# A change to a kernel

A Trainium2 kernel in raw Bass. Each change is traced through the code before it is run; then its result is given, and at the end why.

## The inputs

From the reference program:

~~~python
kernel_name = 'mk_flamingo_gated_d1_seqx_r4_bc7f53'
~~~

The reference program's inputs, by name, type and shape:

~~~text
x: float32 [64, 128, 256]
ctx_1024: float32 [64, 128, 256]
g_xattn: float32 [1]
g_ffn: float32 [1]
L0_xattn_Wq: float32 [256, 256]
L0_xattn_bq: float32 [256]
L0_xattn_Wk: float32 [256, 256]
L0_xattn_bk: float32 [256]
L0_xattn_Wv: float32 [256, 256]
L0_xattn_bv: float32 [256]
L0_xattn_Wo: float32 [256, 256]
L0_xattn_bo: float32 [256]
L0_ffn_w_g: float32 [8, 256]
L0_ffn_c_fc: float32 [8, 256, 1024]
L0_ffn_c_proj: float32 [8, 1024, 256]
~~~

## The kernel

This version passes the check below. Parts that the changes do not touch are left out, as marked.

~~~python
from contextlib import ExitStack
import concourse.bass as bass
from concourse import mybir
F32 = mybir.dt.float32
F32R = mybir.dt.float32r
F16 = mybir.dt.float16
BF16 = mybir.dt.bfloat16
I32 = mybir.dt.int32
ALU = mybir.AluOpType
ACT = mybir.ActivationFunctionType
AX = mybir.AxisListType.X
P = 128
B, S, D = 64, 128, 256
N = B * S
H, HD, W = 16, 16, 16
DC = D // P
GB = 4
GT = GB * S
NGROUP = B // GB
V4 = 4
QB = 32
KW = QB + W
SLOT = 64
KPAD = 16
KS = KPAD + S
EPS = 1e-5
E, TOPK, F = 8, 2, 1024
CAP = max(4, int(1.25 * N * TOPK / E))
NSLOT = E * CAP
ST = NSLOT // P
STE = CAP // P
MT = 512
MTE = CAP // MT
SUB = MT // P
FC = F // P
TRASH = P
SPARE = 2 * SUB
NEG = -1.0e30
C_ID, C_BAND, C_VM, C_TRI, C_ONE = 0, 128, 128 + 512, 128 + 512 + 4, 128 + 512 + 4 + 128
C_I128 = C_ONE + 128
C_I160 = C_I128 + 128
C_TOK = C_I160 + ST
C_E8 = C_TOK + TOPK * B
C_PB = C_E8 + E
C_END = C_PB + 1
def cnt(k, r, per=1):
    return k * (8 * per) + (r + 1) * per
def gcnt(k, r, per=1):
    return k * (2 * per) + (r // 4 + 1) * per
def build_kernel(nc, x, ctxT, gx, gf, wqT, bq, wkT, bk, wvT, bv, woP, bo, wgT, w1, w2, consts, out):
    ctx = ExitStack()
    with ctx:
        def sb(name, shape, dt=F32):
            return ctx.enter_context(nc.sbuf_tensor(name, shape, dt))
        def sem(name):
            return ctx.enter_context(nc.semaphore(name))
        xn_rows = nc.dram_tensor("xn_rows", [N + TRASH, D], F32, kind="Internal").ap()
        cst = sb("cst", [P, C_END])
        ident = cst[:, C_ID:C_ID + P]
        vmask = cst[:, C_VM:C_VM + V4]
        tok_id = cst[:, C_TOK:C_TOK + TOPK * B]
        e_iota = cst[:, C_E8:C_E8 + E]
        identb = sb("identb", [P, P], BF16)
        bandb = sb("bandb", [P, 512], BF16)
        gates = sb("gates", [P, 2])
        gtanh = sb("gtanh", [P, 2])
        logits = sb("logits", [P, B, E])
        att = ctx.enter_context(ExitStack())
        def sa(name, shape, dt=F32):
            return att.enter_context(nc.sbuf_tensor(name, shape, dt))
        def pa(name, shape, dt=F32):
            return att.enter_context(nc.psum_tensor(name, shape, dt))
        ps_g = pa("ps_g", [P, 2, 512])
        ps_s = pa("ps_s", [P, 2, 512])
        ps_p = pa("ps_p", [P, 2, 512])
# ... lines 76 to 115 left out
        eps_t = sa("eps_t", [P, GB])
        zrow = sa("zrow", [P, D])
        const_in, weights_in, bias_in = sem("const_in"), sem("weights_in"), sem("bias_in")
        init_dve, init_pool, init_act = sem("init_dve"), sem("init_pool"), sem("init_act")
# ... lines 120 to 134 left out
        xn2_out = [sem(f"xn2_out{i}") for i in range(2)]
        zero_out = sem("zero_out")
        var_done, var2_done = sem("var_done"), sem("var2_done")
        rstd_done, rstd2_done = sem("rstd_done"), sem("rstd2_done")
        x_g = x.rearrange("(g b s) d -> g s b d", b=GB, s=S)
        c_g = ctxT.rearrange("(c p) (g t) -> g p c t", p=P, t=GT)
        def isint(k):
            return isinstance(k, int)
        def valid(k, r, lag):
            return not isint(k) or (8 * k + r - lag >= 0 and 8 * k + r - lag < B)
        LAGS = 3
        def schedule(eng, step):
            for r in range(4):
                step(0, r)
            with eng.Fori(0, (NGROUP - 2) // 2) as k:
                for r in range(4, 12):
                    step(k, r)
            for r in range(4, 8 + LAGS):
                step((NGROUP - 2) // 2, r)
        def has_next(k, r):
            return not isint(k) or 8 * k + r < B - 4
        block = att.enter_context(nc.Block())
        @block.sync
        def _(sp):
            sp.dma_start(cst[:, :], consts).then_inc(const_in, 16)
            sp.dma_start(gates[:, 0:1], gx.rearrange("(a n) -> a n", a=1).broadcast_to([P, 1])).then_inc(bias_in, 16)
            sp.dma_start(gates[:, 1:2], gf.rearrange("(a n) -> a n", a=1).broadcast_to([P, 1])).then_inc(bias_in, 16)
            sp.dma_start(gbo[:, :], bo.rearrange("(a n) -> a n", a=1).broadcast_to([P, D])).then_inc(bias_in, 16)
            sp.dma_start(bqk[:, 0, :], bq).then_inc(bias_in, 16)
            sp.dma_start(bqk[:, 1, :], bk).then_inc(bias_in, 16)
            sp.dma_start(bv_raw[:, :], bv.rearrange("(a n) -> a n", a=1)).then_inc(bias_in, 16)
            sp.dma_start(xg[:, 0], x_g[0]).then_inc(x_in[0], 16)
            for n, w in enumerate((wqT, wkT, wvT)):
                sp.dma_start(w_raw[:, n], w.rearrange("(c p) n -> p c n", p=P)).then_inc(weights_in, 16)
            sp.dma_start(cg[:, 0], c_g[0]).then_inc(c_in[0], 16)
            sp.dma_start(wo_sb[:, :, :], woP).then_inc(weights_in, 16)
            sp.dma_start(wg_sb[:, :, :], wgT.rearrange("(c p) e -> p c e", p=P)).then_inc(weights_in, 16)
            sp.dma_start(xg[:, 1], x_g[1]).then_inc(x_in[1], 16)
            sp.dma_start(cg[:, 1], c_g[1]).then_inc(c_in[1], 16)
            sp.wait_ge(init_pool, 1)
            sp.dma_start(xn_rows[N:N + TRASH, :], zrow[:, :]).then_inc(zero_out, 16)
            sp.dma_start(out[N:N + TRASH, :], zrow[:, :]).then_inc(zero_out, 16)
            def shift_v(k, r):
                g = (r // 4) % 2
                sp.wait_ge(v_hi, gcnt(k, r))
                sp.wait_ge(v_lo, gcnt(k, r))
                sp.dma_start(vw[QB:P, g, 0], vw[0:P - QB, g, 1]).then_inc(v_shift[g], 16)
            sp.wait_ge(init_dve, 3)
            shift_v(0, 0)
            def step(k, r):
                g = (r // 4) % 2
                if r % 4 == 0 and (not isint(k) or 8 * k + r < B - 8):
                    nxt = (2 * k + r // 4 + 2) % NGROUP
                    sp.wait_ge(xn_done, gcnt(k, r))
                    sp.wait_ge(xb_done, gcnt(k, r))
                    sp.dma_start(xg[:, g], x_g[nxt]).then_inc(x_in[g], 16)
                    sp.wait_ge(c_hi, gcnt(k, r))
                    sp.wait_ge(c_lo, gcnt(k, r))
                    sp.dma_start(cg[:, g], c_g[nxt]).then_inc(c_in[g], 16)
                if valid(k, r, 2):
                    b = r % 2
                    row = (8 * k + r - 2) * S
                    sp.wait_ge(x1_done, cnt(k, r - 2))
                    sp.dma_start(out[bass.ds(row, S), :], x1[:, b]).then_inc(x1_out[b], 16)
                    sp.wait_ge(xn2_done, cnt(k, r - 2))
                    sp.dma_start(xn_rows[bass.ds(row, S), :], xn2[:, b]).then_inc(xn2_out[b], 16)
                if r % 4 == 3 and has_next(k, r):
                    shift_v(k, r + 4)
            schedule(sp, step)
            for b in range(2):
                sp.wait_ge(x1_out[b], 16 * (B // 2))
                sp.wait_ge(xn2_out[b], 16 * (B // 2))
            sp.wait_ge(zero_out, 32)
            for g in range(2):
                sp.wait_ge(x_in[g], 16 * 8)
                sp.wait_ge(c_in[g], 16 * 8)
        @block.gpsimd
        def _(pool):
            pool.memset(zrow[:, :], 0.0).then_inc(init_pool, 1)
            pool.memset(mhalf[:, :], -0.5)
            pool.memset(eps_t[:, :], EPS)
            pool.memset(es[:, :, :, :], 0.0).then_inc(init_pool, 1)
            pool.wait_ge(init_act, 1)
            pool.wait_ge(bias_in, 16 * 6)
            pool.tensor_scalar(gbo[:, :], gbo[:, :], gtanh[:, 0:1], None, ALU.mult).then_inc(init_pool, 1)
            pool.wait_ge(init_pool, 3)
            def split_c(k, r):
                g = (r // 4) % 2
                pool.wait_ge(c_hi, gcnt(k, r))
                pool.tensor_tensor(c_hl[:, 1], cg[:, g], c_hl[:, 0].bitcast(F32), ALU.subtract).then_inc(c_lo, 1)
            def add_xb(k, r):
                g = (r // 4) % 2
                pool.wait_ge(x_in[g], 16 * (k + r // 8 + 1))
                pool.tensor_tensor(xb[:, g], xg[:, g], gbo[:, :].unsqueeze(1).to_broadcast([P, GB, D]), ALU.add).then_inc(xb_done, 1)
            def rstd_in(k, r):
                pool.wait_ge(dve_ln, gcnt(k, r, 2))
                pool.tensor_tensor(var_e[:, :], mv[:, :, 1], eps_t[:, :], ALU.add).then_inc(var_done, 1)
                pool.wait_ge(var_done, gcnt(k, r))
                pool.tensor_tensor(rstd[:, :], var_e[:, :], mhalf[:, 0:GB], ALU.pow).then_inc(rstd_done, 1)
            rstd_in(0, 0)
            split_c(0, 0)
            add_xb(0, 0)
            rstd_in(0, 4)
            def step(k, r):
                if has_next(k, r):
                    if r % 4 == 0:
                        split_c(k, r + 4)
                    if r % 4 == 2:
                        if not isint(k) or r >= 4:
                            pool.wait_ge(x1_done, cnt(k, r - 3))
                        add_xb(k, r + 4)
                if valid(k, r, 2):
                    pool.wait_ge(st2_done, cnt(k, r - 2, 2))
                    pool.tensor_tensor(var_e2[:, :], mv2[:, 1:2], eps_t[:, 0:1], ALU.add).then_inc(var2_done, 1)
                    pool.wait_ge(var2_done, cnt(k, r - 2))
                    pool.tensor_tensor(rstd2[:, :], var_e2[:, :], mhalf[:, 0:1], ALU.pow).then_inc(rstd2_done, 1)
                if r % 4 == 3 and has_next(k, r) and (not isint(k) or 8 * k + r < B - 8):
                    rstd_in(k, r + 5)
            schedule(pool, step)
        @block.scalar
        def _(act):
            act.wait_ge(bias_in, 16 * 6)
            act.activation(gtanh[:, :], gates[:, :], ACT.Tanh).then_inc(init_act, 1)
            act.wait_ge(weights_in, 16 * 5)
            act.activation(w_hl[:, :, 0], w_raw[:, :], ACT.Copy).then_inc(init_act, 1)
            act.activation(bv_hl[:, 0], bv_raw[:, :], ACT.Copy).then_inc(init_act, 1)
            def prep(k, r, part):
                g = (r // 4) % 2
                if part == 0:
                    act.wait_ge(c_in[g], 16 * (k + r // 8 + 1))
                    if not isint(k) or r >= 4:
                        act.wait_ge(v_ps, gcnt(k, r - 4))
                    act.activation(c_hl[:, 0], cg[:, g], ACT.Copy).then_inc(c_hi, 1)
                    act.wait_ge(xT_ps, gcnt(k, r))
                    act.activation(xT_hl[:, 0], ps_g[:, :, :], ACT.Copy).then_inc(xT_hi, 1)
                if part == 1:
                    act.wait_ge(q_ps, gcnt(k, r))
                    if not isint(k) or r >= 4:
                        act.wait_ge(qd_done, gcnt(k, r - 4))
                    for c in range(DC):
                        i = act.activation(q_hl[:, 0, c], ps_g[:, c], ACT.Identity, bias=bqk[:, 0, c:c + 1])
                    i.then_inc(q_hi, 1)
                if part == 2:
                    act.wait_ge(k_ps, gcnt(k, r))
                    if k_first(k, r):
                        act.wait_ge(init_dve, 3)
                    for c in range(DC):
                        i = act.activation(kT[:, g, 0, c, :, KPAD:KS], ps_g[:, c].rearrange("p (b s) -> p b s", b=GB),
                                           ACT.Identity, bias=bqk[:, 1, c:c + 1])
                    i.then_inc(k_hi, 1)
                if part == 3:
                    act.wait_ge(v_ps, gcnt(k, r))
                    act.activation(vw[:, g, 1, 0], ps_g[:, :, :].rearrange("p a (b d) -> p (a b) d", d=D), ACT.Copy).then_inc(v_hi, 1)
            def k_first(k, r):
                return isint(k) and k == 0 and r < 8
            for part in range(4):
                prep(0, 0, part)
            def step(k, r):
                if valid(k, r, 0):
                    act.wait_ge(s_sub, cnt(k, r))
                    win = es[:, r % 2, :, SLOT - KW:SLOT]
                    act.activation(win, win, ACT.Exp, scale=HD ** -0.5).then_inc(e_done, 1)
                if valid(k, r, 1):
                    act.wait_ge(pT_ps, cnt(k, r - 1))
                    act.activation(pT[:, 0], ps_p[:, :, :].rearrange("p a (b n) -> p (a b) n", n=P), ACT.Copy).then_inc(pT_hi, 1)
                if valid(k, r, 2):
                    act.wait_ge(oT_ps, cnt(k, r - 2))
                    act.activation(oT[:, :, :, :], ps_o[0:64, :].rearrange("p (q v s) -> p v q s", q=4, v=V4), ACT.Copy).then_inc(oT_done, 1)
                if valid(k, r, 3):
                    act.wait_ge(x2T_ps, cnt(k, r - 3))
                    act.activation(x2T[:, :, :], ps_m[:, D:2 * D].rearrange("p (c n) -> p c n", c=DC), ACT.Copy).then_inc(x2T_done, 1)
                if has_next(k, r):
                    prep(k, r + 4, r % 4)
            schedule(act, step)
        @block.tensor
        def _(pe):
            def prep(k, r, part):
                g = (r // 4) % 2
                if part == 0:
                    pe.wait_ge(xn_done, gcnt(k, r))
                    if not isint(k) or r >= 4:
                        pe.wait_ge(v_hi, gcnt(k, r - 4))
                        pe.wait_ge(v_lo, gcnt(k, r - 4))
# ... lines 318 to 358 left out
            def scores(k, r):
                g, b = (r // 4) % 2, r % 4
                if b == 0:
                    pe.wait_ge(qd_done, gcnt(k, r))
                    pe.wait_ge(k_hi, gcnt(k, r))
                    pe.wait_ge(k_lo, gcnt(k, r))
                if not isint(k) or r >= 1:
                    pe.wait_ge(s_sub, cnt(k, r - 1))
                if not isint(k) or r >= 2:
                    pe.wait_ge(rinv_done, cnt(k, r - 2))
                if not isint(k) or r >= 4:
                    pe.wait_ge(lg_done, cnt(k, r - 4))
                for half in range(2):
                    rows = slice(64 * half, 64 * half + 64)
                    bank = ps_s[:, half].rearrange("p (n s) -> p n s", s=SLOT)
                    pe.matmul(bank[:, :, 0:KW], identb[:, :], bandb[:, :].rearrange("p (n s) -> p n s", s=SLOT)[:, :, 0:KW],
                              start=True, stop=False)
                    for par in range(2):
                        for c in range(DC):
                            for j in range(2):
                                qb = 2 * j + par
                                for a, w in ((0, 0), (0, 1), (1, 0)):
                                    blk = b * 4 + qb
                                    i = pe.matmul(bank[:, par * 4 + c * 2 + j, 0:KW], qd[rows, g, a, c, blk].rearrange("p v s -> p (v s)"),
                                                  kT[rows, g, w, c, b, qb * QB:qb * QB + KW],
                                                  start=False, stop=(par == 1 and c == 1 and j == 1 and a == 1))
                i.then_inc(s_ps, 1)
            def turn_p(k, r):
                pe.wait_ge(e_done, cnt(k, r))
                if not isint(k) or r >= 1:
                    pe.wait_ge(o_done, cnt(k, r - 1))
                for n in range(8):
                    i = pe.transpose(ps_p[:, n // 4, (n % 4) * P:(n % 4 + 1) * P],
                                     es[:, r % 2, 2 * n:2 * n + 2].rearrange("p a s -> p (a s)"), ident)
                i.then_inc(pT_ps, 1)
            def turn_o(k, r):
                o = osb[:, :, :].rearrange("p (j a h c) d -> p j a (h c d)", j=2, h=2, a=2)
                for qb in range(4):
                    i = pe.transpose(ps_o[0:64, qb * P:(qb + 1) * P], o[:, qb // 2, qb % 2], ident)
                i.then_inc(oT_ps, 1)
# ... lines 399 to 421 left out
            def project_o(k, r):
                pe.wait_ge(oT_done, cnt(k, r))
                if not isint(k) or r >= 1:
                    pe.wait_ge(x2T_done, cnt(k, r - 1))
                for v in range(V4):
                    i = pe.matmul(ps_m[:, 0:D], oT[:, v].rearrange("p q s -> p (q s)"), wo_sb[:, v], start=(v == 0), stop=(v == V4 - 1))
                i.then_inc(y_ps, 1)
            def turn_x2(k, r):
                for c in range(DC):
                    i = pe.transpose(ps_m[:, D + c * P:D + (c + 1) * P], xn2[:, r % 2, c * P:(c + 1) * P], ident)
                i.then_inc(x2T_ps, 1)
            def route(k, r):
                pe.wait_ge(x2T_done, cnt(k, r))
                if not isint(k) or r >= 1:
                    pe.wait_ge(lg_done, cnt(k, r - 1))
                for c in range(DC):
                    i = pe.matmul(ps_s[:, 0, SLOT - E:SLOT], x2T[:, c], wg_sb[:, c], start=(c == 0), stop=(c == DC - 1))
                i.then_inc(lg_ps, 1)
# ... lines 440 to 463 left out
        def _(dve):
# ... lines 465 to 470 left out
            dve.tensor_copy(identb[:, :], ident)
            dve.tensor_copy(bandb[:, :], cst[:, C_BAND:C_BAND + 512]).then_inc(init_dve, 1)
            dve.wait_ge(init_act, 3)
            dve.tensor_tensor(w_hl[:, :, 1], w_raw[:, :], w_hl[:, :, 0].bitcast(F32), ALU.subtract).then_inc(init_dve, 1)
            dve.tensor_tensor(bv_hl[:, 1], bv_raw[:, :], bv_hl[:, 0].bitcast(F32), ALU.subtract).then_inc(init_dve, 1)
            def norm_in(k, r):
                g = (r // 4) % 2
                dve.wait_ge(x_in[g], 16 * (k + r // 8 + 1))
                for b in range(GB):
                    i = dve.bn_stats(stat[:, b], xg[:, g, b])
                i.then_inc(dve_ln, 1)
            def aggregate_in(k, r):
                for b in range(GB):
                    i = dve.bn_aggr(mv[:, b], stat[:, b])
                i.then_inc(dve_ln, 1)
            def norm_out(k, r):
                g = (r // 4) % 2
                dve.wait_ge(rstd_done, gcnt(k, r))
                if not isint(k) or r >= 4:
                    dve.wait_ge(xT_ps, gcnt(k, r - 4))
                for b in range(GB):
                    i = dve.tensor_scalar(xn[:, b], xg[:, g, b], mv[:, b, 0:1], rstd[:, b:b + 1], ALU.subtract, ALU.mult)
                i.then_inc(xn_done, 1)
            def prep(k, r, part):
                g = (r // 4) % 2
                if part == 0:
                    norm_out(k, r)
                    dve.wait_ge(xT_hi, gcnt(k, r))
                    dve.tensor_tensor(xT_hl[:, 1], ps_g[:, :, :], xT_hl[:, 0].bitcast(F32), ALU.subtract).then_inc(xT_lo, 1)
                if part == 1:
                    dve.wait_ge(q_hi, gcnt(k, r))
                    for c in range(DC):
                        i = dve.scalar_tensor_tensor(out=q_hl[:, 1, c], in0=ps_g[:, c], scalar=bqk[:, 0, c:c + 1], in1=q_hl[:, 0, c],
                                                     op0=ALU.add, op1=ALU.subtract)
                    i.then_inc(q_lo, 1)
                    dve.wait_ge(q_lo, gcnt(k, r))
                    for v in range(V4):
                        i = dve.tensor_scalar(qd[:, g, :, :, :, v].rearrange("p a c n s -> p (a c n) s"), q_hl[:, :, :, :].rearrange("p a c (n s) -> p (a c n) s", s=QB),
                                              vmask[:, v:v + 1], None, ALU.mult)
                    i.then_inc(qd_done, 1)
                if part == 2:
                    dve.wait_ge(k_hi, gcnt(k, r))
                    for c in range(DC):
                        i = dve.scalar_tensor_tensor(out=kT[:, g, 1, c, :, KPAD:KS], in0=ps_g[:, c].rearrange("p (b s) -> p b s", b=GB),
                                                     scalar=bqk[:, 1, c:c + 1], in1=kT[:, g, 0, c, :, KPAD:KS],
                                                     op0=ALU.add, op1=ALU.subtract)
                    i.then_inc(k_lo, 1)
                if part == 3:
                    dve.wait_ge(v_hi, gcnt(k, r))
                    dve.tensor_tensor(vw[:, g, 1, 1], ps_g[:, :, :].rearrange("p a (b d) -> p (a b) d", d=D), vw[:, g, 1, 0],
                                      ALU.subtract).then_inc(v_lo, 1)
            norm_in(0, 0)
            dve.wait_ge(dve_ln, 1)
# ... lines 524 to 529 left out
            def soft(k, r):
                sc = ps_s[:, :, :].rearrange("p a (n s) -> p (a n) s", s=SLOT)[:, :, 0:KW]
                dve.wait_ge(s_ps, cnt(k, r))
                dve.tensor_reduce(mx[:, :], sc, AX, ALU.max).then_inc(mx_done, 1)
                dve.wait_ge(mx_done, cnt(k, r))
                if r >= 2 or not isint(k):
                    dve.wait_ge(pT_ps, cnt(k, r - 2))
                else:
                    dve.wait_ge(init_pool, 3)
                dve.tensor_tensor(es[:, r % 2, :, SLOT - KW:SLOT], sc, mx[:, :].unsqueeze(2).to_broadcast([P, 16, KW]),
                                  ALU.subtract).then_inc(s_sub, 1)
            def low_p(k, r):
                dve.wait_ge(pT_hi, cnt(k, r))
                dve.tensor_tensor(pT[:, 1], ps_p[:, :, :].rearrange("p a (b n) -> p (a b) n", n=P), pT[:, 0], ALU.subtract).then_inc(pT_lo, 1)
            def take_o(k, r):
                dve.wait_ge(o_ps, cnt(k, r))
                if not isint(k) or r >= 1:
                    dve.wait_ge(o_done, cnt(k, r - 1))
                dve.reciprocal(rinv[:, :, :], ps_s[:, :, :].rearrange("p j (n s) -> p j n s", s=SLOT)[:, :, :, KW]).then_inc(rinv_done, 1)
                dve.wait_ge(rinv_done, cnt(k, r))
                if not isint(k) or r >= 1:
                    dve.wait_ge(oT_ps, cnt(k, r - 1))
                o = ps_p[:, :, :].rearrange("p a (n d) -> p (a n) d", d=64)
                for v in range(V4):
                    rows = slice(32 * v, 32 * v + 32)
                    i = dve.tensor_tensor(osb[rows], o[rows, :, v * HD:(v + 1) * HD],
                                          rinv[rows].rearrange("p j n -> p (j n)").unsqueeze(2).to_broadcast([32, 16, HD]), ALU.mult)
                i.then_inc(o_done, 1)
            def residual(k, r):
                b, g = r % 2, (r // 4) % 2
                dve.wait_ge(y_ps, cnt(k, r))
                dve.wait_ge(xb_done, gcnt(k, r))
                if not isint(k) or r >= 2:
                    dve.wait_ge(x1_out[b], 16 * (4 * k + r // 2))
                dve.scalar_tensor_tensor(out=x1[:, b], in0=ps_m[:, 0:D], scalar=gtanh[:, 0:1], in1=xb[:, g, r % 4],
                                         op0=ALU.mult, op1=ALU.add).then_inc(x1_done, 1)
                dve.wait_ge(x1_done, cnt(k, r))
                dve.bn_stats(stat2[:, :], x1[:, b]).then_inc(st2_done, 1)
            def aggregate2(k, r):
                dve.bn_aggr(mv2[:, :], stat2[:, :]).then_inc(st2_done, 1)
            def norm2(k, r):
                b = r % 2
                dve.wait_ge(rstd2_done, cnt(k, r))
                if not isint(k) or r >= 2:
                    dve.wait_ge(xn2_out[b], 16 * (4 * k + r // 2))
                    dve.wait_ge(x2T_ps, cnt(k, r - 2))
                dve.tensor_scalar(xn2[:, b], x1[:, b], mv2[:, 0:1], rstd2[:, 0:1], ALU.subtract, ALU.mult).then_inc(xn2_done, 1)
            def keep_logits(k, r):
                dve.wait_ge(lg_ps, cnt(k, r))
                dve.tensor_copy(logits[:, bass.ds(8 * k + r, 1)].rearrange("p a e -> p (a e)"), ps_s[:, 0, SLOT - E:SLOT]).then_inc(lg_done, 1)
            def step(k, r):
# ... lines 581 to 593 left out
                if valid(k, r, 3):
                    keep_logits(k, r - 3)
                ahead = r % 4 == 3 and has_next(k, r) and (not isint(k) or 8 * k + r < B - 8)
                if ahead:
                    norm_in(k, r + 5)
# ... lines 599 to 605 left out
        att.close()
        route_and_experts(nc, ctx, cst, gtanh, logits, xn_rows, w1, w2, out)
def route_and_experts(nc, ctx, cst, gtanh, logits, xn_rows, w1, w2, out):
    def sb(name, shape, dt=F32):
        return ctx.enter_context(nc.sbuf_tensor(name, shape, dt))
    def sem(name):
        return ctx.enter_context(nc.semaphore(name))
    ident = cst[:, C_ID:C_ID + P]
    KT = TOPK * B
    idx_all = sb("idx_all", [P, ST + SPARE], I32)
    p_all = sb("p_all", [P, ST + SPARE])
    w_raw = sb("we_raw", [P, 2, DC * F])
    w_hl = sb("we_hl", [P, 2, 2, 2, DC * F], F32R)
    NPIECE = 8
    PIECE = 2 * DC * F // NPIECE
# ... lines 621 to 623 left out
    def load_weights(sp, e):
        sp.dma_start(w_raw[:, 0].rearrange("p (c f) -> p c f", c=DC), w1_e[e]).then_inc(raw_in, 16)
        sp.dma_start(w_raw[:, 1].rearrange("p (c d) -> p c d", c=FC), w2_e[e]).then_inc(raw_in, 16)
    def piece(t, n):
        return t.rearrange("p l n -> p (l n)")[:, n * PIECE:(n + 1) * PIECE]
    def split_hi(act, buf, n):
        return act.activation(piece(w_hl[:, buf, 0], n), piece(w_raw[:, :], n), ACT.Copy)
    def split_lo(eng, buf, n):
        return eng.tensor_tensor(piece(w_hl[:, buf, 1], n), piece(w_raw[:, :], n), piece(w_hl[:, buf, 0], n).bitcast(F32), ALU.subtract)
    with ExitStack() as rt:
        def sr(name, shape, dt=F32):
            return rt.enter_context(nc.sbuf_tensor(name, shape, dt))
# ... lines 636 to 642 left out
        prob = sr("prob", [P, TOPK, B])
        tot = sr("tot", [P, KT, E])
        sc = [sr(f"scan{i}", [P, KT, E]) for i in range(2)]
        rank = sr("rank", [P, KT])
        valid_t = sr("valid_t", [P, KT])
        slot_f = sr("slot_f", [P, KT])
        slot_i, hi_i, lo_i = sr("slot_i", [P, KT], I32), sr("hi_i", [P, KT], I32), sr("lo_i", [P, KT], I32)
        hi_f, lo_f = sr("hi_f", [P, KT]), sr("lo_f", [P, KT])
        tokv, pval = sr("tokv", [P, KT]), sr("pval", [P, KT])
        NB = 4
        at_row = sr("at_row", [P, NB, P])
        at_col = sr("at_col", [P, NB, 2 * ST])
        ps_pre = rt.enter_context(nc.psum_tensor("ps_pre", [P, 2, 512], F32))
        ps_tot = rt.enter_context(nc.psum_tensor("ps_tot", [P, 2, 512], F32))
        ps_tab = rt.enter_context(nc.psum_tensor("ps_tab", [P, 512], F32))
# ... lines 658 to 660 left out
        def bc(ap):
            return ap.unsqueeze(2).to_broadcast([P, B, E])
        block = rt.enter_context(nc.Block())
        @block.sync
        def _(sp):
            load_weights(sp, 0)
        @block.gpsimd
        def _(pool):
            for n in range(NPIECE):
                pool.wait_ge(w_hi, n + 1)
                split_lo(pool, 0, n).then_inc(w_lo, 1)
        @block.scalar
        def _(act):
            act.wait_ge(raw_in, 32)
            for n in range(NPIECE):
                split_hi(act, 0, n).then_inc(w_hi, 1)
            act.wait_ge(dlt_done, 1)
            act.activation(ex[:, :], dlt[:, :], ACT.Exp).then_inc(exp_done, 1)
        @block.vector
        def _(dve):
            count = [0]
            def then(ins):
                count[0] += 1
                ins.then_inc(seq, 1)
                dve.wait_ge(seq, count[0])
            iota = cst[:, C_E8:C_E8 + E].unsqueeze(1).to_broadcast([P, B, E])
            then(dve.tensor_scalar(io8[:, :], cst[:, C_E8:C_E8 + E], float(E), None, ALU.add))
            src = logits[:, :, :]
            for k in range(TOPK):
                then(dve.tensor_reduce(top[:, k], src, AX, ALU.max))
                then(dve.tensor_tensor(tmp[:, :, :], src, bc(top[:, k]), ALU.is_equal))
                then(dve.scalar_tensor_tensor(out=tmp[:, :, :], in0=tmp[:, :, :], scalar=-float(E),
                                              in1=io8[:, :].unsqueeze(1).to_broadcast([P, B, E]), op0=ALU.mult, op1=ALU.add))
                then(dve.tensor_reduce(eid[:, k], tmp[:, :, :], AX, ALU.min))
                then(dve.tensor_tensor(oh[:, k], iota, bc(eid[:, k]), ALU.is_equal))
                if k == 0:
                    then(dve.scalar_tensor_tensor(out=lg2[:, :, :], in0=oh[:, 0], scalar=-3.0e38, in1=src, op0=ALU.mult, op1=ALU.add))
                    src = lg2[:, :, :]
            dve.tensor_tensor(dlt[:, :], top[:, 1], top[:, 0], ALU.subtract).then_inc(dlt_done, 1)
            dve.wait_ge(exp_done, 1)
            then(dve.tensor_scalar(den[:, :], ex[:, :], 1.0, None, ALU.add))
            then(dve.reciprocal(inv[:, :], den[:, :]))
            then(dve.tensor_scalar(prob[:, 0], inv[:, :], gtanh[:, 1:2], None, ALU.mult))
            then(dve.tensor_tensor(prob[:, 1], prob[:, 0], ex[:, :], ALU.mult))
            dve.wait_ge(sums_ps, 1)
            then(dve.tensor_copy(tot[:, :, :].rearrange("p t e -> p (t e)"), ps_tot[:, :, :].rearrange("p a b -> p (a b)")))
            a, d = tot, 1
            n = 0
            while d < KT:
                b = sc[n % 2]
                dve.tensor_copy(b[:, 0:d], a[:, 0:d])
                then(dve.tensor_tensor(b[:, d:KT], a[:, d:KT], a[:, 0:KT - d], ALU.add))
                a, d, n = b, 2 * d, n + 1
            b = sc[n % 2]
            then(dve.tensor_tensor(b[:, :, :], a[:, :, :], tot[:, :, :], ALU.subtract))
            flat = b[:, :, :].rearrange("p t e -> p (t e)")
            then(dve.tensor_tensor(flat, ps_pre[:, :, :].rearrange("p a b -> p (a b)"), flat, ALU.add))
            then(dve.tensor_tensor(b[:, :, :], b[:, :, :], oh[:, :, :, :].rearrange("p k t e -> p (k t) e"), ALU.mult))
            then(dve.tensor_reduce(rank[:, :], b[:, :, :], AX, ALU.add))
            then(dve.tensor_scalar(valid_t[:, :], rank[:, :], float(CAP), None, ALU.is_lt))
            then(dve.scalar_tensor_tensor(out=slot_f[:, :], in0=eid[:, :, :].rearrange("p k t -> p (k t)"), scalar=float(CAP), in1=rank[:, :],
                                          op0=ALU.mult, op1=ALU.add))
            then(dve.tensor_copy(slot_i[:, :], slot_f[:, :]))
            dve.tensor_scalar(hi_i[:, :], slot_i[:, :], 7, None, ALU.arith_shift_right)
            then(dve.tensor_scalar(lo_i[:, :], slot_i[:, :], P - 1, None, ALU.bitwise_and))
            dve.tensor_copy(hi_f[:, :], hi_i[:, :])
            then(dve.tensor_copy(lo_f[:, :], lo_i[:, :]))
            then(dve.scalar_tensor_tensor(out=hi_f[:, :], in0=hi_f[:, :], scalar=1.0, in1=valid_t[:, :], op0=ALU.add, op1=ALU.mult))
            dve.tensor_scalar(hi_f[:, :], hi_f[:, :], -1.0, None, ALU.add)
            dve.tensor_tensor(tokv[:, :], cst[:, C_TOK:C_TOK + KT], lo_f[:, :], ALU.subtract)
            then(dve.tensor_tensor(pval[:, :], prob[:, :, :].rearrange("p k t -> p (k t)"), valid_t[:, :], ALU.mult))
            def hot(t, j):
                dve.tensor_scalar(at_row[:, j], cst[:, C_I128:C_I128 + P], lo_f[:, bass.ds(t, 1)], None, ALU.is_equal)
                dve.tensor_scalar(at_col[:, j, 0:ST], cst[:, C_I160:C_I160 + ST], hi_f[:, bass.ds(t, 1)], tokv[:, bass.ds(t, 1)],
                                  ALU.is_equal, ALU.mult)
                dve.tensor_scalar(at_col[:, j, ST:2 * ST], cst[:, C_I160:C_I160 + ST], hi_f[:, bass.ds(t, 1)], pval[:, bass.ds(t, 1)],
                                  ALU.is_equal, ALU.mult).then_inc(hot_done, 1)
            for j in range(NB):
                hot(j, j)
            with dve.Fori(1, KT // NB) as q:
                for j in range(NB):
                    dve.wait_ge(hot_used, NB * q - NB + j + 1)
                    hot(NB * q + j, j)
            dve.wait_ge(table_ps, 1)
            dve.tensor_copy(p_all[:, 0:ST], ps_tab[:, ST:2 * ST])
            dve.memset(p_all[:, ST:ST + SPARE], 0.0)
            dve.tensor_scalar(idx_all[:, 0:ST], ps_tab[:, 0:ST], cst[:, C_PB:C_PB + 1], None, ALU.add)
            dve.tensor_copy(idx_all[:, ST:ST + SPARE], cst[:, C_PB:C_PB + 1].to_broadcast([P, SPARE]))
        @block.tensor
        def _(pe):
            pe.wait_ge(dlt_done, 1)
            for k in range(TOPK):
                rows = oh[:, k].rearrange("p t e -> p (t e)")
                pe.matmul(ps_pre[:, k], cst[:, C_TRI:C_TRI + P], rows, start=True, stop=True)
                i = pe.matmul(ps_tot[:, k], cst[:, C_ONE:C_ONE + P], rows, start=True, stop=True)
            i.then_inc(sums_ps, 1)
            def place(n, j, first, last):
                pe.wait_ge(hot_done, n)
                return pe.matmul(ps_tab[:, 0:2 * ST], at_row[:, j], at_col[:, j], start=first, stop=last)
            for j in range(NB):
                place(j + 1, j, j == 0, False).then_inc(hot_used, 1)
            with pe.Fori(1, KT // NB - 1) as q:
                for j in range(NB):
                    place(NB * q + j + 1, j, False, False).then_inc(hot_used, 1)
            for j in range(NB):
                i = place(KT - NB + j + 1, j, False, j == NB - 1)
            i.then_inc(table_ps, 1)
    RM = 2 * MTE
    idx_st = sb("idx_st", [P, RM, SUB], I32)
    p_st = sb("p_st", [P, RM, SUB])
    rows_in = sb("rows_in", [P, 2, SUB, D])
    xT = sb("xe_T", [P, 2, 2, DC, MT], F32R)
    r_sb = sb("r_sb", [P, 2, MT])
    sq_sb = sb("sq_sb", [P, 2, MT])
    HR = 4
    h_hl = sb("h_hl", [P, HR, 2, MT], F32R)
    y_sb = sb("y_sb", [P, 2, SUB, D])
    ps_x = ctx.enter_context(nc.psum_tensor("pe_x", [P, DC, 512], F32))
    ps_h = ctx.enter_context(nc.psum_tensor("pe_h", [P, 2, 512], F32))
    ps_y = ctx.enter_context(nc.psum_tensor("pe_y", [P, SUB, 512], F32))
    gate_t = sb("gate_t", [P, 3])
    staged, gate_done = sem("staged"), sem("gate_done")
    g_in = [sem(f"g_in{i}") for i in range(2)]
    xe_ps, xe_hi, xe_lo = sem("xe_ps"), sem("xe_hi"), sem("xe_lo")
    h_ps, relu_done, sq_done, h_hi, h_lo, g2_done = sem("h_ps"), sem("relu_done"), sem("sq_done"), sem("h_hi"), sem("h_lo"), sem("g2_done")
    ye_ps, ye_sb, y_out = sem("ye_ps"), sem("ye_sb"), sem("y_out")
    X0 = 1
    GATES = 5 * RM + 1
    def mc(k, r):
        return k * RM + (r + 1)
    def nch(k, r, f):
        return k * (RM * FC) + (r * FC + f + 1)
    block = ctx.enter_context(nc.Block())
    @block.sync
    def _(sp):
        with sp.Fori(0, E // 2) as k:
            for h in range(2):
                sp.wait_ge(w_hi, (2 * k + h + 1) * NPIECE)
                sp.wait_ge(w_lo, (2 * k + h + 1) * NPIECE)
                load_weights(sp, (2 * k + h + 1) % E)
        sp.wait_ge(raw_in, 32 * (E + 1))
    @block.gpsimd
    def _(pool):
        def gate(k, r, n):
            pool.wait_ge(gate_done, k * GATES + (5 * r + n + 1))
            pool.tensor_tensor(gate_t[:, 0:1], ident[:, 0:1], ident[:, 0:1], ALU.add).then_inc(gate_done, 1)
        def gather(k, r, first=False):
            b = r % 2
            pool.wait_ge(staged, mc(k, r))
            if not first:
                pool.wait_ge(xe_ps, X0 + mc(k, r) - 2)
                gate(k, r - 1, 0)
            for s in range(SUB):
                pool.indirect_dma_start(rows_in[:, b, s], None, xn_rows,
                                        bass.IndirectOffsetOnAxis(ap=idx_st[:, r % RM, s:s + 1], axis=0)).then_inc(g_in[b], 16)
        def scatter(k, r):
            for s in range(SUB):
                pool.wait_ge(ye_sb, X0 + 4 * mc(k, r) - 3 + s)
                if r > 0 or s > 0:
                    pool.wait_ge(y_out, 64 * mc(k, r) - 64 + 16 * s)
                gate(k, r, s + 1)
                pool.indirect_dma_start(out, bass.IndirectOffsetOnAxis(ap=idx_st[:, r % RM, s:s + 1], axis=0),
                                        y_sb[:, r % 2, s], None, compute_op=ALU.add).then_inc(y_out, 16)
        pool.tensor_tensor(gate_t[:, 0:1], ident[:, 0:1], ident[:, 0:1], ALU.add).then_inc(gate_done, 1)
        gather(0, 0, True)
        with pool.Fori(0, E // 2) as k:
            for r in range(RM):
                gather(k, r + 1)
                if r % MTE in (1, 2):
                    for n in range(4):
                        m = (r % MTE - 1) * 4 + n
                        pool.wait_ge(w_hi, (2 * k + r // MTE + 1) * NPIECE + m + 1)
                        split_lo(pool, 1 - r // MTE, m).then_inc(w_lo, 1)
                scatter(k, r)
            pool.wait_ge(y_out, 64 * mc(k, RM - 1))
            gate(k, RM, 0)
        pool.wait_ge(y_out, 16 * ST)
        pool.wait_ge(g_in[0], 64 * (NSLOT // MT // 2 + 1))
        pool.wait_ge(g_in[1], 64 * (NSLOT // MT // 2))
    @block.scalar
    def _(act):
        def x_hi(k, r):
            act.wait_ge(xe_ps, X0 + mc(k, r))
            act.activation(xT[:, r % 2, 0], ps_x[:, :, :], ACT.Copy).then_inc(xe_hi, 1)
        def evac(k, r):
            for s in range(SUB):
                if s < SUB - 1:
                    act.wait_ge(ye_ps, (SUB - 1) * (mc(k, r) - 1) + s + 1)
                else:
                    act.wait_ge(g2_done, nch(k, r, FC - 1))
                act.activation(y_sb[:, r % 2, s], ps_y[:, s, 0:D], ACT.Copy, scale=p_st[:, r, s:s + 1]).then_inc(ye_sb, 1)
        act.activation(gate_t[:, 2:3], ident[:, 0:1], ACT.Copy).then_inc(ye_sb, X0)
        x_hi(0, 0)
        with act.Fori(0, E // 2) as k:
            for r in range(RM):
                for f in range(FC):
                    n = r * FC + f
                    if f == 2 and r > 0:
                        if r > 1:
                            act.wait_ge(y_out, 64 * mc(k, r - 3))
                        else:
                            act.wait_ge(gate_done, X0 + k * GATES)
                        evac(k, r - 1)
                    act.wait_ge(h_ps, nch(k, r, f))
                    if n >= 2:
                        act.wait_ge(sq_done, nch(k, r, f) - 2)
                    act.activation(r_sb[:, f % 2], ps_h[:, f % 2], ACT.Relu).then_inc(relu_done, 1)
                    act.wait_ge(relu_done, nch(k, r, f))
                    if n >= HR:
                        act.wait_ge(g2_done, nch(k, r, f) - HR)
                    act.activation(h_hl[:, f % HR, 0], r_sb[:, f % 2], ACT.Square).then_inc(h_hi, 1)
                    if f == 5:
                        x_hi(k, r + 1)
                    if r % MTE == 1:
                        if f == 0:
                            act.wait_ge(raw_in, 32 * (2 * k + r // MTE + 2))
                        split_hi(act, 1 - r // MTE, f).then_inc(w_hi, 1)
            act.wait_ge(y_out, 64 * mc(k, RM - 3))
            evac(k, RM - 1)
    @block.tensor
    def _(pe):
        def turn(k, r):
            b = r % 2
            pe.wait_ge(g_in[b], 64 * (MTE * k + r // 2 + 1))
            if not (isinstance(k, int) and r == 0):
                pe.wait_ge(xe_lo, mc(k, r) - 1)
            for c in range(DC):
                for s in range(SUB):
                    i = pe.transpose(ps_x[:, c, s * P:(s + 1) * P], rows_in[:, b, s, c * P:(c + 1) * P], ident)
            i.then_inc(xe_ps, 1)
        def first_layer(k, r, f):
            e = r // MTE
            if f == 0:
                pe.wait_ge(xe_hi, mc(k, r))
                pe.wait_ge(xe_lo, mc(k, r))
                if r % MTE == 0:
                    pe.wait_ge(w_hi, (2 * k + e + 1) * NPIECE)
                    pe.wait_ge(w_lo, (2 * k + e + 1) * NPIECE)
            if r * FC + f >= 2:
                pe.wait_ge(relu_done, nch(k, r, f) - 2)
            n = 0
            for c in range(DC):
                for w, a in ((0, 0), (0, 1), (1, 0)):
                    i = pe.matmul(ps_h[:, f % 2], w_hl[:, e, w, 0, c * F + f * P:c * F + (f + 1) * P], xT[:, r % 2, a, c],
                                  start=(n == 0), stop=(n == 3 * DC - 1))
                    n += 1
            i.then_inc(h_ps, 1)
        def second_layer(k, r, f):
            e = r // MTE
            pe.wait_ge(h_hi, nch(k, r, f))
            pe.wait_ge(h_lo, nch(k, r, f))
            for s in range(SUB):
                if f == 0 and r > 0:
                    pe.wait_ge(ye_sb, X0 + 4 * mc(k, r - 1) - 3 + s)
                if f == 0 and r == 0 and s == 0:
                    pe.wait_ge(ye_sb, X0 + k * (4 * RM))
                for a, w in ((0, 0), (0, 1), (1, 0)):
                    i = pe.matmul(ps_y[:, s, 0:D], h_hl[:, f % HR, a, s * P:(s + 1) * P], w_hl[:, e, w, 1, f * D:(f + 1) * D],
                                  start=(f == 0 and a == 0 and w == 0), stop=(f == FC - 1 and a == 1))
                if f == FC - 1 and s < SUB - 1:
                    i.then_inc(ye_ps, 1)
            i.then_inc(g2_done, 1)
        LAG = 2
        pe.transpose(ps_h[:, 0, 0:P], ident, ident).then_inc(xe_ps, X0)
        turn(0, 0)
        with pe.Fori(0, E // 2) as k:
            for r in range(RM):
                for f in range(FC):
                    first_layer(k, r, f)
                    if f == 4:
                        turn(k, r + 1)
                    n = r * FC + f - LAG
                    if n >= 0:
                        second_layer(k, n // FC, n % FC)
            for n in range(RM * FC - LAG, RM * FC):
                second_layer(k, n // FC, n % FC)
    @block.vector
    def _(dve):
        def stage(k, r):
            dve.tensor_copy(p_st[:, r % RM], p_all[:, bass.ds((k * RM + r) * SUB, SUB)])
            dve.tensor_copy(idx_st[:, r % RM], idx_all[:, bass.ds((k * RM + r) * SUB, SUB)]).then_inc(staged, 1)
        def x_lo(k, r):
            dve.wait_ge(xe_hi, mc(k, r))
            dve.tensor_tensor(xT[:, r % 2, 1], ps_x[:, :, :], xT[:, r % 2, 0].bitcast(F32), ALU.subtract).then_inc(xe_lo, 1)
        stage(0, 0)
        stage(0, 1)
        x_lo(0, 0)
        with dve.Fori(0, E // 2) as k:
            for r in range(RM):
                for f in range(FC):
                    n = r * FC + f
                    dve.wait_ge(relu_done, nch(k, r, f))
                    dve.tensor_tensor(sq_sb[:, f % 2], r_sb[:, f % 2], r_sb[:, f % 2], ALU.mult).then_inc(sq_done, 1)
                    dve.wait_ge(sq_done, nch(k, r, f))
                    dve.wait_ge(h_hi, nch(k, r, f))
                    dve.tensor_tensor(h_hl[:, f % HR, 1], sq_sb[:, f % 2], h_hl[:, f % HR, 0].bitcast(F32), ALU.subtract).then_inc(h_lo, 1)
                    if f == 3:
                        stage(k, r + 2)
                    if f == 5:
                        x_lo(k, r + 1)
def pack_constants():
    import numpy as np
    c = np.zeros((P, C_END), np.float32)
    p = np.arange(P)
    c[:, C_ID:C_ID + P] = np.eye(P)
    q = p % QB
    for half_block in range(8):
        par, j = half_block // 4, half_block % 2
        qb = 2 * j + par
        k = np.arange(KW)
        ok = (k[None] >= q[:, None] + 1) & (k[None] <= q[:, None] + W)
        if qb == 0:
            ok &= (k[None] - q[:, None] - 1) <= q[:, None]
        c[:, C_BAND + half_block * SLOT:C_BAND + half_block * SLOT + KW] = np.where(ok, 0.0, NEG)
    c[:, C_VM:C_VM + V4] = ((p[:, None] % 64) // 16) == np.arange(V4)[None]
    c[:, C_TRI:C_TRI + P] = p[:, None] < p[None]
    c[:, C_ONE:C_ONE + P] = 1.0
    c[:, C_I128:C_I128 + P] = p[None]
    c[:, C_I160:C_I160 + ST] = np.arange(ST)[None]
    c[:, C_TOK:C_TOK + TOPK * B] = (np.arange(TOPK * B)[None] % B) * S + p[:, None] - N
    c[:, C_E8:C_E8 + E] = np.arange(E)[None]
    c[:, C_PB] = p + N
    return c
def kernel(x, ctx_1024, g_xattn, g_ffn, L0_xattn_Wq, L0_xattn_bq, L0_xattn_Wk, L0_xattn_bk, L0_xattn_Wv, L0_xattn_bv,
           L0_xattn_Wo, L0_xattn_bo, L0_ffn_w_g, L0_ffn_c_fc, L0_ffn_c_proj):
    import numpy as np
    import concourse.bacc as bacc
    from concourse.bass_utils import run_bass_kernel_spmd
    def lay(a, *steps):
        a = np.asarray(a)
        for kind, how in steps:
            a = a.reshape(how) if kind == "reshape" else a.transpose(how)
        return np.ascontiguousarray(a)
    arrays = {
        "x": lay(x, ("reshape", (N, D))),
        "ctxT": lay(ctx_1024, ("reshape", (N, D)), ("turn", (1, 0))),
        "gx": lay(g_xattn),
        "gf": lay(g_ffn),
        "wqT": lay(L0_xattn_Wq, ("turn", (1, 0))),
        "bq": lay(L0_xattn_bq, ("reshape", (DC, P)), ("turn", (1, 0))),
        "wkT": lay(L0_xattn_Wk, ("turn", (1, 0))),
        "bk": lay(L0_xattn_bk, ("reshape", (DC, P)), ("turn", (1, 0))),
        "wvT": lay(L0_xattn_Wv, ("turn", (1, 0))),
        "bv": lay(L0_xattn_bv),
        "woP": lay(L0_xattn_Wo, ("turn", (1, 0)), ("reshape", (DC, 2, V4, HD, D)), ("turn", (1, 0, 3, 2, 4)), ("reshape", (64, V4, D))),
        "bo": lay(L0_xattn_bo),
        "wgT": lay(L0_ffn_w_g, ("turn", (1, 0))),
        "w1": lay(L0_ffn_c_fc),
        "w2": lay(L0_ffn_c_proj),
        "consts": pack_constants(),
    }
    nc = bacc.Bacc("TRN2", target_bir_lowering=False, num_devices=1)
    args = [nc.dram_tensor(f"in_{n}", a.shape, mybir.dt.from_np(a.dtype), kind="ExternalInput").ap() for n, a in arrays.items()]
    args.append(nc.dram_tensor("out_rows", (N + TRASH, D), F32, kind="ExternalOutput").ap())
    build_kernel(nc, *args)
    r = run_bass_kernel_spmd(nc, [{f"in_{n}": a for n, a in arrays.items()}], core_ids=[0])
    return r.results[0]["out_rows"][:N].reshape(B, S, D)
~~~

## The check

Each version is built for the chip and then run in the instruction-level simulator with its race detector on. The run must end, and the outputs must be finite and agree with the reference within bounds. A version can fail by a data race, a semaphore race, a deadlock, NaN or inf, wrong values, a read of memory that it has not written, or a refusal by the build. The simulator fills memory that was never written with NaN and refuses most reads of bytes that still belong to an earlier tile.

## Change 1, to the kernel above

~~~diff
--- before.py
+++ after.py
@@ -809,23 +809,24 @@
             pool.wait_ge(staged, mc(k, r))
             if not first:
                 pool.wait_ge(xe_ps, X0 + mc(k, r) - 2)
-                gate(k, r - 1, 0)
+                gate(k, r - 2, 0)
             for s in range(SUB):
                 pool.indirect_dma_start(rows_in[:, b, s], None, xn_rows,
                                         bass.IndirectOffsetOnAxis(ap=idx_st[:, r % RM, s:s + 1], axis=0)).then_inc(g_in[b], 16)
         def scatter(k, r):
             for s in range(SUB):
                 pool.wait_ge(ye_sb, X0 + 4 * mc(k, r) - 3 + s)
-                if r > 0 or s > 0:
-                    pool.wait_ge(y_out, 64 * mc(k, r) - 64 + 16 * s)
+                if r % MTE == 0 and r > 0 and s == 0:
+                    pool.wait_ge(y_out, 64 * mc(k, r - 1))
                 gate(k, r, s + 1)
                 pool.indirect_dma_start(out, bass.IndirectOffsetOnAxis(ap=idx_st[:, r % RM, s:s + 1], axis=0),
                                         y_sb[:, r % 2, s], None, compute_op=ALU.add).then_inc(y_out, 16)
         pool.tensor_tensor(gate_t[:, 0:1], ident[:, 0:1], ident[:, 0:1], ALU.add).then_inc(gate_done, 1)
         gather(0, 0, True)
+        gather(0, 1, True)
         with pool.Fori(0, E // 2) as k:
             for r in range(RM):
-                gather(k, r + 1)
+                gather(k, r + 2)
                 if r % MTE in (1, 2):
                     for n in range(4):
                         m = (r % MTE - 1) * 4 + n
@@ -836,7 +837,7 @@
             gate(k, RM, 0)
         pool.wait_ge(y_out, 16 * ST)
         pool.wait_ge(g_in[0], 64 * (NSLOT // MT // 2 + 1))
-        pool.wait_ge(g_in[1], 64 * (NSLOT // MT // 2))
+        pool.wait_ge(g_in[1], 64 * (NSLOT // MT // 2 + 1))
     @block.scalar
     def _(act):
         def x_hi(k, r):
~~~

### Trace

1. The hunks in order:
 - `gather` calls `gate(k, r - 2, 0)` instead of `gate(k, r - 1, 0)` (`gate_done`).
 - `scatter` loses the `y_out` wait that stood under `if r > 0 or s > 0`. It keeps one only at `r % MTE == 0 and r > 0 and s == 0` (`y_out`, `out`, `idx_st`, `y_sb`).
 - The prologue adds `gather(0, 1, True)`, and the loop calls `gather(k, r + 2)` (`rows_in`, `g_in`, `staged`, `xe_ps`).
 - The last `g_in[1]` wait gains 64.

2. Constants: CAP = int(1.25·8192·2/8) = 2560, MTE = 5, RM = 10, SUB = 4, ST = 160, NSLOT/MT = 40, GATES = 51.

3. Does the gate count stay right? The loop trip r calls `gather(k, r + 2)`, whose gate waits for `k*51 + 5r + 1`. Before, `gather(k, r + 1)` with `r - 1` gave the same value. The opening add gives 1. Trip 0 waits 1, then scatter waits 2 to 5, and trip 1 waits 6. The trailing `gate(k, RM, 0)` waits 51k+51, and the next block starts at 51(k+1)+1. The counts match.

4. Is `rows_in` overwritten before PE has read it? `gather(k, r + 2)` waits `xe_ps >= 1 + (10k + r + 3) - 2 = 10k + r + 2`. PE's dummy gives 1 and `turn(k, r)` brings it to 10k+r+2. So the transposes out of buffer r%2 have completed. The gathers 0 and 1 in the prologue use fresh halves. This is closed by `pool.wait_ge(xe_ps, X0 + mc(k, r) - 2)`.

5. Are indices staged? `stage(0, 0)` and `stage(0, 1)` give 2, which covers the prologue. `gather(k, r + 2)` needs 10k+r+3, reached by `stage(k, r + 2)` at f = 3 of trip r. The last, `stage(3, 11)`, reads columns 164 to 167 of 168, and SPARE = 8 columns were filled with trash indices. In bounds and written.

6. Deadlock? At trip r Pool waits for DVE f = 3 of trip r. That DVE step needs Act past f = 2, hence `evac(k, r-1)`, whose `y_out` threshold concerns r-3. Pool has already issued `scatter(k, r-1)` by then. PE's turn(k, r+1) needs a gather issued on trip r-1. The weight splits on trips 1 and 2 precede r = 5. No cycle appears.

7. `g_in`: 42 gathers, 21 per parity, each worth 64. The last waits are 64·21 for both. `turn(3, 10)` waits 64·(15+5+1) = 64·21 on `g_in[0]`. Two tiles never share one parity in flight, by step 4.

8. Now `scatter`. Trip 0, s = 0: wait `ye_sb >= 1+4-3 = 2`, gate, DMA. s = 1: wait `ye_sb >= 3`, gate, DMA. Nothing waits on `y_out` between them. The gate waits on a Pool add, not on DMA completion. Both are `compute_op=ALU.add` DMAs into `out`. The Trainium skill's DMA page says that an accumulate reads its destination and writes it later, and that another accumulate to the same bytes must wait for the earlier semaphore, the same ring included.

9. Do the rows really overlap? Real tokens within one expert are distinct, so valid rows differ. Empty slots keep a table value of 0, so `idx_all` becomes `p + N`, the same trash row for partition p in every column. About 2048 of 2560 slots are used on average, so the tail of an expert has several columns naming rows N..N+127. On trip 4 the four scatters can all add into the same `out` rows with no order. A detector that takes the indirect destination as all of `out` meets the pair already at s = 0 and s = 1 of trip 0. Values there are scaled by zero, and `[:N]` drops the rows, so numbers would survive; the ordering would not.

10. Across experts: at r = 5 the wait is 64·mc(k, 4) = 64(10k+5), all issued scatters, so it is exact. At r = 0 the block's tail `pool.wait_ge(y_out, 64 * mc(k, RM - 1))` covers it.

11. Act's waits: trip 3 waits `y_out >= 64·mc(0, 0) = 64` before `evac(0, 2)` overwrites `y_sb[:, 0]`, which scatter(0, 0) reads. `evac(0, 1)` ran on trip 2, so scatter(0, 1) may be in flight too. By the `y_out` count alone, its engine increments could fill the 64 while one scatter of tile 0 is unfinished. By that count alone the wait may no longer be exact; that would be both a semaphore ambiguity and a possible race on `y_sb`. Formerly the serial wait made it exact.

12. Weighing: the gather lookahead closes. The removed `y_out` waits leave unordered accumulates into `out` from trip 0, s = 1 (certainly on the trash rows later), before the ambiguous `y_out` wait on Act's trip 3 (ambiguous if step 11's doubt holds). The forecast is a data race on `out`, with the semaphore race second. A pass would need same-queue DMAs to be treated as ordered.

Verdict before the run: it fails with a data race (chance of passing: 20 in 100).

### Result

The version failed with a data race.

~~~text
RaceCondition: Single-core race (core 0)
READ(out_rows) without proper synchronization with prior op WRITE(out_rows) that updates y_out to 256, but this READ only waited on y_out >= 192. Both are SDMA packets (numbered per (queue, engine) ring, over the whole run, in the order their producers registered them): prior is packet #39 on SWDGE queue 0 (qPoolDynamic) engine 8; current is packet #44 on SWDGE queue 0 (qPoolDynamic) engine 8: same ring (engine 8), but no packet from #39 up to (not including) #44 carries DMB, and a bit on the later packet itself orders nothing before it. Remedy: DMB on the earlier packet (or one between them)  [cut]
Prior Instruction I-5093 :  PL DMACopy out=[dt.float32@out_rows_set:[[256, 8320], [1, 256]]] in=[dt.float32@y_sb_set+1792:[[2048, 128], [1, 256]], dt.int32@idx_st_set+15:[[40, 128], [1, 1]], R[Pool_last_index_5091]] queue=qPoolDynamic mode=Copy oob_is_err=True cce_op=AluOpType.add single_packet=False ant_dge_precooked=False  update:S[y_out]+=16
Current Instruction I-5125 :  PL DMACopy out=[dt.float32@out_rows_set:[[256, 8320], [1, 256]]] in=[dt.float32@y_sb_set:[[2048, 128], [1, 256]], dt.int32@idx_st_set+16:[[40, 128], [1, 1]], R[Pool_last_index_5123]] queue=qPoolDynamic mode=Copy oob_is_err=True cce_op=AluOpType.add single_packet=False ant_dge_precooked=False  update:S[y_out]+=16
~~~

## Trying a fix

Step 9 found it: `idx_st_set+15` and `+16` are columns (3, 3) and (4, 0), sharing trash rows; y_out >= 192 comes from Act before `evac(0, 4)`, the 256 from the prior scatter. The message is cut. Distinct trash rows keep scatters free; step 11's wait gets parity semaphores.

~~~diff
--- before.py
+++ after.py
@@ -34,5 +34,5 @@
 SUB = MT // P
 FC = F // P
-TRASH = P
+TRASH = CAP
 SPARE = 2 * SUB
 NEG = -1.0e30
@@ -173,6 +173,7 @@
             sp.dma_start(cg[:, 1], c_g[1]).then_inc(c_in[1], 16)
             sp.wait_ge(init_pool, 1)
-            sp.dma_start(xn_rows[N:N + TRASH, :], zrow[:, :]).then_inc(zero_out, 16)
-            sp.dma_start(out[N:N + TRASH, :], zrow[:, :]).then_inc(zero_out, 16)
+            for c in range(STE):
+                sp.dma_start(xn_rows[N + c * P:N + (c + 1) * P, :], zrow[:, :]).then_inc(zero_out, 16)
+                sp.dma_start(out[N + c * P:N + (c + 1) * P, :], zrow[:, :]).then_inc(zero_out, 16)
             def shift_v(k, r):
                 g = (r // 4) % 2
@@ -205,5 +206,5 @@
                 sp.wait_ge(x1_out[b], 16 * (B // 2))
                 sp.wait_ge(xn2_out[b], 16 * (B // 2))
-            sp.wait_ge(zero_out, 32)
+            sp.wait_ge(zero_out, 32 * STE)
             for g in range(2):
                 sp.wait_ge(x_in[g], 16 * 8)
@@ -650,4 +651,5 @@
         hi_f, lo_f = sr("hi_f", [P, KT]), sr("lo_f", [P, KT])
         tokv, pval = sr("tokv", [P, KT]), sr("pval", [P, KT])
+        trash_row, slot_row = sr("trash_row", [P, STE]), sr("slot_row", [P, ST])
         NB = 4
         at_row = sr("at_row", [P, NB, P])
@@ -728,5 +730,5 @@
             then(dve.scalar_tensor_tensor(out=hi_f[:, :], in0=hi_f[:, :], scalar=1.0, in1=valid_t[:, :], op0=ALU.add, op1=ALU.mult))
             dve.tensor_scalar(hi_f[:, :], hi_f[:, :], -1.0, None, ALU.add)
-            dve.tensor_tensor(tokv[:, :], cst[:, C_TOK:C_TOK + KT], lo_f[:, :], ALU.subtract)
+            dve.tensor_tensor(tokv[:, :], cst[:, C_TOK:C_TOK + KT], rank[:, :], ALU.subtract)
             then(dve.tensor_tensor(pval[:, :], prob[:, :, :].rearrange("p k t -> p (k t)"), valid_t[:, :], ALU.mult))
             def hot(t, j):
@@ -745,5 +747,9 @@
             dve.tensor_copy(p_all[:, 0:ST], ps_tab[:, ST:2 * ST])
             dve.memset(p_all[:, ST:ST + SPARE], 0.0)
-            dve.tensor_scalar(idx_all[:, 0:ST], ps_tab[:, 0:ST], cst[:, C_PB:C_PB + 1], None, ALU.add)
+            then(dve.scalar_tensor_tensor(out=trash_row[:, :], in0=cst[:, C_I160:C_I160 + STE], scalar=float(P),
+                                          in1=cst[:, C_PB:C_PB + 1].to_broadcast([P, STE]), op0=ALU.mult, op1=ALU.add))
+            then(dve.tensor_tensor(slot_row[:, :].rearrange("p (e s) -> p e s", s=STE), ps_tab[:, 0:ST].rearrange("p (e s) -> p e s", s=STE),
+                                   trash_row[:, :].unsqueeze(1).to_broadcast([P, E, STE]), ALU.add))
+            dve.tensor_copy(idx_all[:, 0:ST], slot_row[:, :])
             dve.tensor_copy(idx_all[:, ST:ST + SPARE], cst[:, C_PB:C_PB + 1].to_broadcast([P, SPARE]))
         @block.tensor
@@ -784,5 +790,8 @@
     xe_ps, xe_hi, xe_lo = sem("xe_ps"), sem("xe_hi"), sem("xe_lo")
     h_ps, relu_done, sq_done, h_hi, h_lo, g2_done = sem("h_ps"), sem("relu_done"), sem("sq_done"), sem("h_hi"), sem("h_lo"), sem("g2_done")
-    ye_ps, ye_sb, y_out = sem("ye_ps"), sem("ye_sb"), sem("y_out")
+    ye_ps, ye_sb = sem("ye_ps"), sem("ye_sb")
+    y_out = [sem(f"y_out{i}") for i in range(2)]
+    def yc(k, r):
+        return 64 * (MTE * k + r // 2 + 1)
     X0 = 1
     GATES = 5 * RM + 1
@@ -818,8 +827,9 @@
                 pool.wait_ge(ye_sb, X0 + 4 * mc(k, r) - 3 + s)
                 if r % MTE == 0 and r > 0 and s == 0:
-                    pool.wait_ge(y_out, 64 * mc(k, r - 1))
+                    pool.wait_ge(y_out[(r - 2) % 2], yc(k, r - 2))
+                    pool.wait_ge(y_out[(r - 1) % 2], yc(k, r - 1))
                 gate(k, r, s + 1)
                 pool.indirect_dma_start(out, bass.IndirectOffsetOnAxis(ap=idx_st[:, r % RM, s:s + 1], axis=0),
-                                        y_sb[:, r % 2, s], None, compute_op=ALU.add).then_inc(y_out, 16)
+                                        y_sb[:, r % 2, s], None, compute_op=ALU.add).then_inc(y_out[r % 2], 16)
         pool.tensor_tensor(gate_t[:, 0:1], ident[:, 0:1], ident[:, 0:1], ALU.add).then_inc(gate_done, 1)
         gather(0, 0, True)
@@ -834,7 +844,9 @@
                         split_lo(pool, 1 - r // MTE, m).then_inc(w_lo, 1)
                 scatter(k, r)
-            pool.wait_ge(y_out, 64 * mc(k, RM - 1))
+            pool.wait_ge(y_out[0], yc(k, RM - 2))
+            pool.wait_ge(y_out[1], yc(k, RM - 1))
             gate(k, RM, 0)
-        pool.wait_ge(y_out, 16 * ST)
+        pool.wait_ge(y_out[0], 8 * ST)
+        pool.wait_ge(y_out[1], 8 * ST)
         pool.wait_ge(g_in[0], 64 * (NSLOT // MT // 2 + 1))
         pool.wait_ge(g_in[1], 64 * (NSLOT // MT // 2 + 1))
@@ -859,5 +871,5 @@
                     if f == 2 and r > 0:
                         if r > 1:
-                            act.wait_ge(y_out, 64 * mc(k, r - 3))
+                            act.wait_ge(y_out[(r - 3) % 2], yc(k, r - 3))
                         else:
                             act.wait_ge(gate_done, X0 + k * GATES)
@@ -877,5 +889,5 @@
                             act.wait_ge(raw_in, 32 * (2 * k + r // MTE + 2))
                         split_hi(act, 1 - r // MTE, f).then_inc(w_hi, 1)
-            act.wait_ge(y_out, 64 * mc(k, RM - 3))
+            act.wait_ge(y_out[(RM - 3) % 2], yc(k, RM - 3))
             evac(k, RM - 1)
     @block.tensor
~~~

Within an expert each slot now names its own row: a token, or N + rank. `rank` replaces `lo_f` in `tokv`, so the added column offset cancels for filled slots. Expert boundaries wait on both parities: 5 tiles a block each, 1280 at the end. Act's waits are exact, because the next scatter of a parity follows its wait. New risks are the 40 zeroing DMAs, counted to 640, the larger DRAM tensors, and a race in a left-out line. A pass is likelier than not. Chance of passing: 77 in 100.

The patched version passed the check.

The run confirms that the check accepts distinct trash rows together with parity semaphores; it was not run on a chip. The patch cures the overlap inside an expert, keeps the gather lookahead and leaves the scatters of an expert unchained. It gives up DRAM space, 20 times the trash rows in `xn_rows` and `out`, and 38 more zeroing DMAs. The parity semaphores were not tested alone, so their need is not proven by a run.

## Why change 1 failed

The deciding rule, in the Trainium skill's DMA page, is that an accumulate beside another access of the same bytes needs the earlier DMA's semaphore, same ring included. The removed line `pool.wait_ge(y_out, 64 * mc(k, r) - 64 + 16 * s)` had completed each accumulating scatter before the next.

By the code a chip could lose only zero addends in this pair, on rows that `[:N]` drops (not run).

The trace in hindsight. Steps 8 and 9 decided it: no `y_out` wait between scatters, and one shared trash row per partition.

Step 12 is false in placing the fault "from trip 0, s = 1 ... before the ambiguous `y_out` wait on Act's trip 3". The reported pair is trip 3, s = 3 against trip 4, s = 0, after that wait. Step 9 only says what a detector that takes the destination as "all of `out`" would meet; this detector does not take it so, since the earlier pairs, from trip 0 on, drew no report.

The failing run passed that wait without a report, which settles nothing for a chip. In the patched version each parity has its own semaphore.

To carry over. When waits between accumulating indirect scatters are removed, list the rows that padding slots name as well as the real ones: a dummy row shared by several DMAs is an overlap even if its value is never used.
